# A change to a kernel

A Trainium2 kernel in Tile for eight cores. Each change is traced through the code before it is run; then its result is given, and at the end why.

## The inputs

From the reference program:

~~~python
kernel_name = 'mk_decoder_postln_d1_seqx_r4_e9d6dc'
~~~

The reference program's inputs, by name, type and shape, before any split over the cores:

~~~text
x: bfloat16 [8, 112, 256]
ctx_1024: bfloat16 [8, 375, 256]
L0_attn_qkv_w: bfloat16 [768, 256]
L0_attn_qkv_b: bfloat16 [768]
L0_attn_proj_w: bfloat16 [256, 256]
L0_attn_proj_b: bfloat16 [256]
L0_xattn_ln_gamma: bfloat16 [256]
L0_xattn_ln_beta: bfloat16 [256]
L0_xattn_w_q: bfloat16 [256, 1024]
L0_xattn_w_kv: bfloat16 [256, 2048]
L0_xattn_w_out: bfloat16 [1024, 256]
L0_xattn_b_out: bfloat16 [256]
L0_xattn_gate: bfloat16 [1]
L0_ffn_gate_w: bfloat16 [256, 8]
L0_ffn_ew1: bfloat16 [8, 256, 512]
L0_ffn_ew2: bfloat16 [8, 256, 512]
L0_ffn_ew3: bfloat16 [8, 512, 256]
L0_ffn_sw1: bfloat16 [256, 512]
L0_ffn_sw2: bfloat16 [256, 512]
L0_ffn_sw3: bfloat16 [512, 256]
~~~

## The kernel

This version passes the check below.

~~~python
import math
import numpy as np
import ml_dtypes
import concourse.bass as bass
import concourse.tile as tile
from concourse import mybir
from concourse.replica_groups import get_cc_xor_peer_info
BF = mybir.dt.bfloat16
F32 = mybir.dt.float32
F32R = mybir.dt.float32r
I32 = mybir.dt.int32
ACT = mybir.ActivationFunctionType
ALU = mybir.AluOpType
AX = mybir.AxisListType
ET = mybir.EngineType
EPS = 1e-5
LNEXP = "natural_log_exp_and_others"
SILU = "silu_and_others"
N = 112
HD = 16
KB = 125
P_CAP = 2.0**120
L_SCALE = 2.0**-64
RL_MAX = 35.0
RL_MIN = -80.0
O_MAX = 2.0**96
R_LIM = 1e30
def input_shard_spec():
    return {"ctx_1024": (("core_a", "core_b", "hbm"), None, None)}
def _consts():
    ident = np.eye(128, dtype=np.float32)
    perm = np.zeros((128, 160), np.float32)
    for t in range(2):
        for h in range(2):
            for d in range(16):
                r = h * 16 + d
                perm[t * 32 + r, t * 64 + r] = 1.0
                if d < 8:
                    perm[t * 32 + r + 8, t * 64 + 32 + r] = -1.0
                else:
                    perm[t * 32 + r - 8, t * 64 + 32 + r] = 1.0
    for i in range(32):
        perm[64 + i, 128 + i] = 1.0
    iota = np.tile(np.arange(8, dtype=np.float32)[None, :], (128, 1))
    inv = 1.0 / 10000.0 ** (np.arange(0, HD, 2, dtype=np.float32) / HD)
    fr = np.arange(N, dtype=np.float32)[:, None] * inv[None, :]
    emb = np.concatenate([fr, fr], axis=-1)
    cos = np.tile(np.cos(emb).T, (8, 1))
    sin = np.tile(np.sin(emb).T, (8, 1))
    m0 = ((np.arange(128) % 32) < 16).astype(np.float32)[:, None]
    cb = np.concatenate([ident, perm, iota], axis=1).astype(ml_dtypes.bfloat16)
    cf = np.concatenate([cos, sin, m0, 1.0 - m0], axis=1).astype(np.float32)
    return cb, cf
def kernel(tc, ins, outs):
    nc = tc.nc
    out = outs[0]
    cb_np, cf_np = _consts()
    cb_d = nc.inline_tensor(cb_np, name="cbf")
    cf_d = nc.inline_tensor(cf_np, name="cff")
    V, A, T, G = nc.vector, nc.scalar, nc.tensor, nc.gpsimd
    from contextlib import ExitStack
    with ExitStack() as es:
        P = es.enter_context(tc.tile_pool(name="main", bufs=1))
        PS = es.enter_context(tc.tile_pool(name="ps", bufs=1, space=bass.MemoryType.PSUM))
        psum = PS.tile([128, 8, 512], F32, name="psum")
        def bank(i, shape, dt=F32):
            ap = psum[0 : shape[0], i, :]
            if dt != F32:
                ap = ap.bitcast(dt)
            ap = ap[:, 0 : math.prod(shape[1:])]
            ax = "abcd"[: len(shape) - 1]
            if len(ax) > 1:
                ap = ap.rearrange(f"p ({' '.join(ax)}) -> p {' '.join(ax)}", **dict(zip(ax, shape[1:])))
            return ap
        def sb(shape, dt, nm, **kw):
            return P.tile(shape, dt, name=nm, **kw)
        x, ctx = ins["x"], ins["ctx_1024"]
        es.enter_context(
            tc.manual_schedule(engines={ET.PE, ET.Activation, ET.DVE, ET.Pool, ET.SP})
        )
        wz = sb([128, 512], BF, "wz")
        V.memset(wz[:], 0.0)
        ones = sb([128, 128], BF, "ones")
        V.memset(ones[:], 1.0)
        epsc = sb([128, 2], F32, "epsc")
        V.memset(epsc[:, 0:1], EPS)
        V.memset(epsc[:, 1:2], EPS * EPS / (1.0 + EPS))
        cb = sb([128, 296], BF, "cb")
        cf = sb([128, 226], F32, "cf")
        xs = sb([128, 7, 256], BF, "xs")
        xf = x.rearrange("b n d -> (b n) d").rearrange("(t p) d -> p t d", p=128)
        nc.sync.dma_start(out=xs[:, 0:2, :], in_=xf[:, 0:2, :])
        A.dma_start(out=cb[:], in_=cb_d[:, :])
        pid_s = nc.sync.partition_id()
        wqkv = sb([96, 256], BF, "wqkv")
        bqkv = sb([96, 1], BF, "bqkv")
        wv = ins["L0_attn_qkv_w"].rearrange("(s r) d -> s r d", s=3)
        bv = ins["L0_attn_qkv_b"].rearrange("(s r o) -> s r o", s=3, o=1)
        nc.sync.dma_start(out=wqkv[:], in_=wv[:, bass.ds(pid_s * 32, 32), :])
        A.dma_start(out=xs[:, 2:4, :], in_=xf[:, 2:4, :])
        A.dma_start(out=xs[:, 4:7, :], in_=xf[:, 4:7, :])
        nc.sync.dma_start(out=bqkv[:], in_=bv[:, bass.ds(pid_s * 32, 32), :])
        nc.sync.dma_start(out=cf[:], in_=cf_d[:, :])
        cx = sb([KB, 3, 256], BF, "cx")
        A.dma_start(out=cx[:], in_=ctx[0].rearrange("(p k) d -> p k d", k=3))
        wkv = sb([128, 2, 2048], BF, "wkv")
        wkv_r = ins["L0_xattn_w_kv"].rearrange("(k p) m -> p k m", p=128)
        nc.sync.dma_start(out=wkv[:, :, 0:1024], in_=wkv_r[:, :, 0:1024])
        nc.sync.dma_start(out=wkv[:, :, 1024:2048], in_=wkv_r[:, :, 1024:2048])
        every = sb([N, 8, 256], BF, "every")
        G.memset(every[:], 0.0)
        wp = sb([128, 2, 256], BF, "wp")
        G.dma_start(out=wp[:], in_=ins["L0_attn_proj_w"].rearrange("(k p) m -> p k m", p=128))
        pb = sb([N, 256], BF, "pb")
        G.dma_start(out=pb[:], in_=ins["L0_attn_proj_b"].rearrange("(o d) -> o d", o=1).to_broadcast([N, 256]))
        gb = sb([128, 2, 2], BF, "gb")
        G.dma_start(out=gb[:, 0, :], in_=ins["L0_xattn_ln_gamma"].rearrange("(k p) -> p k", p=128))
        G.dma_start(out=gb[:, 1, :], in_=ins["L0_xattn_ln_beta"].rearrange("(k p) -> p k", p=128))
        xc = sb([N, 256], BF, "xc")
        nc.sync.dma_start(out=xc[:], in_=x[bass.ds(pid_s, 1), :, :].rearrange("o n d -> (o n) d"))
        wq = sb([128, 2, 1024], BF, "wq")
        nc.sync.dma_start(out=wq[:], in_=ins["L0_xattn_w_q"].rearrange("(k p) m -> p k m", p=128))
        wo = sb([128, 8, 256], BF, "wo")
        wo_r = ins["L0_xattn_w_out"].rearrange("(q t r d) m -> t r d q m", t=2, r=2, d=64)
        for t in range(2):
            for r in range(2):
                nc.sync.dma_start(out=wo[t * 64 : (t + 1) * 64].rearrange("d (q r) m -> r d q m", r=2)[r], in_=wo_r[t, r])
        w1 = sb([128, 9, 2, 512], BF, "w1")
        w2 = sb([128, 9, 2, 512], BF, "w2")
        w3 = sb([128, 9, 4, 256], BF, "w3")
        nc.sync.dma_start(out=w1[:, 8], in_=ins["L0_ffn_sw1"].rearrange("(k p) m -> p k m", p=128))
        nc.sync.dma_start(out=w2[:, 8], in_=ins["L0_ffn_sw2"].rearrange("(k p) m -> p k m", p=128))
        nc.sync.dma_start(out=w3[:, 8], in_=ins["L0_ffn_sw3"].rearrange("(k p) m -> p k m", p=128))
        for e0 in range(0, 8, 2):
            for (w, nm) in ((w1, "L0_ffn_ew1"), (w2, "L0_ffn_ew2"), (w3, "L0_ffn_ew3")):
                nc.sync.dma_start(
                    out=w[:, e0 : e0 + 2],
                    in_=ins[nm][e0 : e0 + 2].rearrange("e (k p) m -> p e k m", p=128),
                )
        ident = cb[:, 0:128]
        perm = cb[0:96, 128:288]
        cosT = cf[:, 0:112]
        sinT = cf[:, 112:224]
        A.preload_act_table_set(LNEXP)
        vx = sb([KB, 3, 16, 65], BF, "vx")
        wpp = sb([128, 2, 16, 32], BF, "wpp")
        vv = sb([N, 8, 2, 32], BF, "vv")
        for q in range(2):
            G.tensor_copy(wpp[:, :, :, q * 16 : q * 16 + 16], wp[:].rearrange("p k (j d) -> p k j d", d=16))
        gt = sb([N, 1], BF, "gt")
        G.dma_start(out=gt[:], in_=ins["L0_xattn_gate"].rearrange("(o d) -> o d", o=1).to_broadcast([N, 1]))
        bo = sb([N, 256], BF, "bo")
        G.dma_start(out=bo[:], in_=ins["L0_xattn_b_out"].rearrange("(o d) -> o d", o=1).to_broadcast([N, 256]))
        gw = sb([128, 2, 8], BF, "gw")
        G.dma_start(out=gw[:], in_=ins["L0_ffn_gate_w"].rearrange("(k p) m -> p k m", p=128))
        G.memset(vx[:, :, :, 64:65], 1.0)
        xpb = sb([N, 256], F32, "xpb")
        G.tensor_tensor(xpb[:], xc[:], pb[:], op=ALU.add)
        gwr = sb([128, 2, 8], F32R, "gwr")
        G.tensor_copy(gwr[:], gw[:])
        identf = sb([N, N], F32, "identf")
        G.tensor_copy(identf[:], ident[0:N, 0:N])
        identr = sb([N, N], F32R, "identr")
        G.tensor_copy(identr[:], ident[0:N, 0:N])
        onesr = sb([N, 128], F32R, "onesr")
        G.tensor_copy(onesr[:], ones[0:N, :])
        iota8 = sb([N, 8], F32, "iota8")
        G.tensor_copy(iota8[:], cb[0:N, 288:296])
        gbf = sb([128, 2, 2], F32, "gbf")
        G.tensor_scalar(gbf[:, 0, :], gb[:, 0, :], (1.0 + EPS) ** -0.5, None, op0=ALU.mult)
        G.tensor_copy(gbf[:, 1, :], gb[:, 1, :])
        bad = sb([128, 30], BF, "bad")
        G.memset(bad[:], 0.0)
        dps = bank(5, [128, 512])
        def fill(n, c=512, p=None):
            d = dps if p is None else p
            for _ in range(n):
                T.matmul(d[:, d.shape[1] - c :], lhsT=wz[:, 0 : d.shape[0]], rhs=wz[:, 0:c], start=True, stop=True)
        fill(5)
        xT = sb([128, 2, 896], BF, "xT")
        for u in range(4):
            nt = 2 if u < 3 else 1
            pt = bank(u, [128, 2, 2, 128], BF)
            for j in range(nt):
                for k in range(2):
                    T.transpose(pt[:, k, j, :], xs[:, 2 * u + j, k * 128 : (k + 1) * 128], ident)
            o = xT[:, :, u * 256 : u * 256 + nt * 128].rearrange("p k (j t) -> p k j t", j=nt)
            if u % 2 == 0:
                V.tensor_copy(o, pt[:, :, 0:nt, :])
            else:
                A.copy(o, pt[:, :, 0:nt, :])
        wT = sb([128, 2, 160], BF, "wT")
        pw = [bank(4, [128, 160]), bank(0, [128, 160])]
        for k in range(2):
            T.matmul(pw[k][:], lhsT=wqkv[:, k * 128 : (k + 1) * 128], rhs=perm, start=True, stop=True)
        V.tensor_copy(wT[:, 0], pw[0][:])
        A.copy(wT[:, 1], pw[1][:])
        cT = sb([128, 2, 3, KB], BF, "cT")
        pc = bank(5, [128, 2, 3, 128], BF)
        for b in range(3):
            for k in range(2):
                T.transpose(pc[:, k, b, 0:KB], cx[:, b, k * 128 : (k + 1) * 128], ident[0:KB, 0:KB])
        bq = sb([128, 4], F32, "bq")
        pbq = bank(6, [128, 4])
        for g in range(4):
            for t in range(4):
                T.matmul(pbq[g * 32 : (g + 1) * 32, t : t + 1], lhsT=perm[:, t * 32 : (t + 1) * 32], rhs=bqkv[:], start=True, stop=True)
        A.copy(bq[:], pbq[:])
        A.copy(cT[:], pc[:, :, :, 0:KB])
        wpT = sb([128, 4, 256], F32R, "wpT")
        def wp_tr(a2, bk):
            pw4 = bank(bk, [128, 2, 256], BF)
            for a in (2 * a2, 2 * a2 + 1):
                for k in range(2):
                    T.transpose(pw4[:, a % 2, k * 128 : (k + 1) * 128], wpp[:, k, 4 * a : 4 * a + 4, :].rearrange("p j d -> p (j d)"), ident)
            return pw4
        def qk_proj(bk, col):
            p = bank(bk, [128, 224])
            for k in range(2):
                for g in range(4):
                    T.matmul(
                        p[g * 32 : (g + 1) * 32, :],
                        lhsT=wT[:, k, col : col + 32],
                        rhs=xT[:, k, g * 224 : (g + 1) * 224],
                        start=(k == 0),
                        stop=(k == 1),
                    )
            return p
        def b2(ap):
            return ap.rearrange("p (b n) -> p b n", b=2)
        rot = {}
        def rope_mul(p, t, o):
            r = sb([128, 224], F32, f"rt{t}{o}")
            tab = (cosT, sinT)[o]
            V.scalar_tensor_tensor(b2(r[:]), b2(p[:]), bq[:, 2 * t + o : 2 * t + o + 1], tab[:, None, :].to_broadcast([128, 2, 112]), op0=ALU.add, op1=ALU.mult)
            rot[t, o] = r
        qa_ = qk_proj(7, 0)
        qb_ = qk_proj(0, 32)
        ka_ = qk_proj(1, 64)
        kb_ = qk_proj(2, 96)
        rope_mul(qa_, 0, 0)
        rope_mul(qb_, 0, 1)
        rope_mul(ka_, 1, 0)
        q0 = sb([128, 224], F32, "q0")
        V.tensor_tensor(q0[:], rot[0, 0][:], rot[0, 1][:], op=ALU.add)
        rope_mul(kb_, 1, 1)
        kr = sb([128, 224], F32R, "kr")
        V.tensor_tensor(kr[:], rot[1, 0][:], rot[1, 1][:], op=ALU.add)
        wp0 = wp_tr(0, 6)
        A.activation(wpT[:, 0:2], wp0[:], ACT.Copy, scale=L_SCALE)
        qm = sb([128, 2, 224], F32R, "qm")
        for h in range(2):
            A.activation(qm[:, h, :], q0[:], ACT.Copy, scale=cf[:, 224 + h : 225 + h])
        pv = bank(3, [N, 8, 32])
        T.matmul(pv[:], lhsT=bqkv[:].to_broadcast([96, N]), rhs=perm[:, None, 128:160].to_broadcast([96, 8, 32]), start=True, stop=False)
        for b in range(8):
            for k in range(2):
                T.matmul(pv[:, b, :], lhsT=xT[:, k, b * N : (b + 1) * N], rhs=wT[:, k, 128:160], start=False, stop=(k == 1 and b == 7))
        pvr = pv[:].rearrange("p b (h d) -> p b h d", h=2)
        V.tensor_copy(vv[:, :, :, 0:16], pvr)
        V.tensor_tensor(vv[:, :, :, 16:32], pvr, vv[:, :, :, 0:16], op=ALU.subtract)
        wp1 = wp_tr(1, 5)
        kT = sb([128, 8, 375], BF, "kT")
        pks = {}
        def kevac(m, eng):
            if eng is A:
                A.copy(kT[:, m, :], pks[m][:])
            else:
                eng.tensor_copy(kT[:, m, :], pks[m][:])
        def kprep(m, bk, eng):
            pks[m] = bank(bk, [128, 375])
            for k in range(2):
                T.matmul(pks[m][:], lhsT=wkv[:, k, m * 128 : (m + 1) * 128], rhs=cT[:, k].rearrange("p b t -> p (b t)"), start=(k == 0), stop=(k == 1))
            if eng is not None:
                kevac(m, eng)
        def rfill(n, bk):
            fill(n, 512, bank(bk, [128, 512]))
        pvs = {}
        def vevac(b, hf, eng):
            o = vx[:, b, hf * 8 : hf * 8 + 8, 0:64]
            i_ = pvs[b, hf][:].rearrange("p (h d) -> p h d", h=8)
            if eng is A:
                A.copy(o, i_)
            else:
                eng.tensor_copy(o, i_)
        def vprep(b, hf, bk, eng):
            pvs[b, hf] = bank(bk, [KB, 512])
            for k in range(2):
                T.matmul(pvs[b, hf][:], lhsT=cT[:, k, b, :], rhs=wkv[:, k, 1024 + hf * 512 : 1536 + hf * 512], start=(k == 0), stop=(k == 1))
            if eng is not None:
                vevac(b, hf, eng)
        eg = sb([N, 1], F32, "eg")
        tg = sb([N, 1], F32, "tg")
        def gate_prep():
            eg1 = sb([N, 1], F32, "eg1")
            V.tensor_scalar(eg1[:], eg[:], 1.0, None, op0=ALU.add)
            eg2 = sb([N, 1], F32, "eg2")
            V.reciprocal(eg2[:], eg1[:])
            V.tensor_scalar(tg[:], eg2[:], -2.0, 1.0, op0=ALU.mult, op1=ALU.add)
        flag, tiles = {}, {}
        def chain(safe):
            sfx = "s" if safe else ""
            def t_(shape, dt, nm, **kw):
                if nm not in tiles or kw:
                    tiles[nm] = sb(shape, dt, nm + sfx, **kw)
                return tiles[nm]
            def diag(nm, p):
                dg = t_([N, 4, N], BF, p)
                V.tensor_tensor(dg[:], ident[0:N, None, 0:N].to_broadcast([N, 4, N]), nm[:, :, None].to_broadcast([N, 4, N]), op=ALU.mult)
                return dg
            def stats(r, nm):
                st = t_([N, 6], F32, f"st{nm}")
                V.bn_stats(st[:], r[:])
                ag = t_([N, 2], F32, f"ag{nm}")
                V.bn_aggr(ag[:], st[:])
                return ag
            def centered(r, ag, nm):
                c = t_([N, 256], BF, f"c{nm}")
                V.tensor_scalar(c[:], r[:], ag[:, 0:1], None, op0=ALU.subtract)
                return c
            def rstd_of(ag, eps, nm):
                rs = t_([N, 1], F32, f"rs{nm}")
                ln = t_([N, 1], F32, f"ln{nm}")
                A.activation(ln[:], ag[:, 1:2], ACT.Ln, bias=epsc[0:N, 0:1] if eps == EPS else epsc[0:N, 1:2])
                A.activation(rs[:], ln[:], ACT.Exp, scale=-0.5)
                return rs
            if safe:
                A.preload_act_table_set(LNEXP)
            pT = t_([N, 2, 8, 112], BF, "pT")
            sbank = [7, 0, 1, 6]
            def smatmul(st, g, start):
                for b in range(2):
                    T.matmul(st[:, :, b, :], lhsT=kr[g * 32 : (g + 1) * 32, b * N : (b + 1) * N], rhs=qm[g * 32 : (g + 1) * 32, :, b * N : (b + 1) * N], start=start, stop=(start or b == 1))
            po = None
            rl = t_([128, 2, 224], F32, "rl")
            rc = t_([128, 2, 224], F32, "rc")
            oT = t_([128, 4, 112], F32R, "oT")
            def pvhalf(f):
                for c in range(4):
                    rhs = pT[:, :, 4 * f : 4 * f + 4, :].rearrange("p h b (i a c) -> p c a h (b i)", a=4, c=4)
                    for a in range(4):
                        T.matmul(sm[c * 32 : (c + 1) * 32, a, :, 4 * f : 4 * f + 4, :].rearrange("p h b i -> p h (b i)"), lhsT=ones[0:N, 0:32], rhs=rhs[:, c, a], start=True, stop=True)
                for b in range(4 * f, 4 * f + 4):
                    for h in range(2):
                        pg = pT[:, h, b, :].rearrange("p (i a c) -> p c a i", a=4, c=4)
                        for c in range(4):
                            T.matmul(po[c * 32 : (c + 1) * 32, :, h, b, :], lhsT=vv[:, b, h, :], rhs=pg[:, c], start=True, stop=True)
            def lnhalf(f):
                smv = sm[:, :, :, 4 * f : 4 * f + 4, :].rearrange("p a h b i -> p a h (b i)")
                rlv = rl[:, f].rearrange("p (a h r) -> p a h r", a=4, h=2)
                A.activation(rlv, smv, ACT.Ln, scale=L_SCALE)
                A.activation(rc[:, f], rl[:, f], ACT.Exp, scale=-1.0)
            def ohalf(f):
                oTv = oT[:].rearrange("p a (h b i) -> p a h b i", h=2, b=8)[:, :, :, 4 * f : 4 * f + 4, :].rearrange("p a h b i -> p a h (b i)")
                pov = po[:, :, :, 4 * f : 4 * f + 4, :].rearrange("p a h b i -> p a h (b i)")
                V.tensor_tensor(oTv, pov, rc[:, f].rearrange("p (a h r) -> p a h r", a=4, h=2), op=ALU.mult)
            def expo(g, st):
                pg = pT[:, :, 2 * g : 2 * g + 2, :]
                A.activation(pg, st[:], ACT.Exp, scale=0.25)
                if not safe:
                    V.tensor_scalar(pg, pg, P_CAP, None, op0=ALU.min)
            if safe:
                for g in range(4):
                    s = bank(4 + g % 2, [N, 2, 2, 112])
                    for h in range(2):
                        for b in range(2):
                            T.matmul(s[:, h, b, :], lhsT=qm[g * 32 : (g + 1) * 32, h, b * N : (b + 1) * N], rhs=kr[g * 32 : (g + 1) * 32, b * N : (b + 1) * N], start=True, stop=True)
                    nm = t_([N, 4], BF, f"nma{g}")
                    V.tensor_reduce(nm[:], s[:].rearrange("p h b k -> p (h b) k"), axis=AX.X, op=ALU.max, negate=True)
                    dg = diag(nm, f"dga{g}")
                    st = bank(sbank[g], [N, 2, 2, 112])
                    T.matmul(st[:].rearrange("p h b n -> p (h b n)"), lhsT=ones[0:N, 0:N], rhs=dg[:].rearrange("p j n -> p (j n)"), start=True, stop=False)
                    smatmul(st, g, False)
                    expo(g, st)
                po = bank(2, [128, 4, 2, 8, 7])
                sm = bank(3, [128, 4, 2, 8, 7])
                for f in range(2):
                    pvhalf(f)
                    lnhalf(f)
                    ohalf(f)
            else:
                sts = [bank(sbank[g], [N, 2, 2, 112]) for g in range(4)]
                for b in range(2):
                    for g in range(4):
                        T.matmul(sts[g][:, :, b, :], lhsT=kr[g * 32 : (g + 1) * 32, b * N : (b + 1) * N], rhs=qm[g * 32 : (g + 1) * 32, :, b * N : (b + 1) * N], start=True, stop=True)
                kevac(1, V)
                kprep(2, 4, None)
                expo(0, sts[0])
                kprep(3, 7, None)
                expo(1, sts[1])
                kevac(2, V)
                po = bank(2, [128, 4, 2, 8, 7])
                sm = bank(3, [128, 4, 2, 8, 7])
                pvhalf(0)
                kprep(4, 0, None)
                expo(2, sts[2])
                expo(3, sts[3])
                kevac(3, V)
                lnhalf(0)
                pvhalf(1)
                kprep(5, 4, None)
                ohalf(0)
                lnhalf(1)
                A.activation(eg[:], gt[:], ACT.Exp, scale=2.0)
                A.activation(wpT[:, 2:4], wp1[:], ACT.Copy, scale=L_SCALE)
                kprep(6, 6, None)
                vprep(0, 0, 1, None)
                kevac(4, A)
                kevac(5, A)
                vevac(0, 0, A)
                ohalf(1)
                kevac(6, V)
            if not safe:
                rlf = rl[:].rearrange("p f n -> p (f n)")
                oTf = oT[:].rearrange("p a n -> p (a n)").bitcast(F32)
                fl = sb([128, 4, 448], F32, "fl")
                for c, (src, lim, op) in enumerate(((rlf, RL_MAX, ALU.is_le), (rlf, RL_MIN, ALU.is_ge), (oTf, O_MAX, ALU.is_le), (oTf, -O_MAX, ALU.is_ge))):
                    G.tensor_scalar(fl[:, c], src, lim, 0.0, op0=op, op1=ALU.is_equal)
                G.tensor_tensor(fl[:, 0:2], fl[:, 0:2], fl[:, 2:4], op=ALU.add)
                G.tensor_tensor(fl[:, 0], fl[:, 0], fl[:, 1], op=ALU.add)
                for n in (224, 112, 56, 28, 14):
                    G.tensor_tensor(fl[:, 0, 0:n], fl[:, 0, 0:n], fl[:, 0, n : 2 * n], op=ALU.add)
                G.tensor_copy(bad[:, 0:14], fl[:, 0, 0:14])
            pp = bank(3, [N, 256])
            for a in range(4):
                T.matmul(pp[:], lhsT=oT[:, a, :], rhs=wpT[:, a, :], start=(a == 0), stop=(a == 3))
            if not safe:
                vprep(1, 0, 4, A)
                kprep(7, 5, None)
                vprep(2, 0, 0, None)
                vprep(0, 1, 1, None)
            r1 = t_([N, 256], F32, "r1")
            V.tensor_tensor(r1[:], pp[:], xpb[:], op=ALU.add)
            ag1 = stats(r1, "1")
            rsn = rstd_of(ag1, EPS * EPS / (1.0 + EPS), "n")
            xn = t_([N, 256], BF, "xn")
            c1 = centered(r1, ag1, "1")
            V.tensor_scalar(xn[:], c1[:], rsn[:], None, op0=ALU.mult)
            if not safe:
                vevac(2, 0, A)
                kevac(7, V)
            xnT = t_([128, 2, N], BF, "xnT")
            for k in range(2):
                pxn = bank((2, 3)[k], [128, 128], BF)
                T.transpose(pxn[:, 0:N], xn[:, k * 128 : (k + 1) * 128], ident[0:N, 0:N])
                if k == 0:
                    A.activation(xnT[:, k, :], pxn[:, 0:N], ACT.Identity, scale=gbf[:, 0, k : k + 1], bias=gbf[:, 1, k : k + 1])
                else:
                    V.tensor_scalar(xnT[:, k, :], pxn[:, 0:N], gbf[:, 0, k : k + 1], gbf[:, 1, k : k + 1], op0=ALU.mult, op1=ALU.add)
            if not safe:
                vprep(1, 1, 7, None)
            rs1 = rstd_of(ag1, EPS, "1")
            qT = t_([128, 8, N], BF, "qT")
            if not safe:
                vevac(0, 1, V)
            for u in range(4):
                pq = bank((6, 4, 3, 2)[u], [128, 2, N])
                for m in range(2):
                    mm = 2 * u + m
                    for k in range(2):
                        T.matmul(pq[:, m, :], lhsT=wq[:, k, mm * 128 : (mm + 1) * 128], rhs=xnT[:, k, :], start=(k == 0), stop=(k == 1))
                if u % 2 == 0:
                    A.copy(qT[:, 2 * u : 2 * u + 2, :], pq[:])
                else:
                    V.tensor_copy(qT[:, 2 * u : 2 * u + 2, :], pq[:])
            if not safe:
                vevac(1, 1, V)
                gate_prep()
            rv = t_([N, 16, 1], F32, "rv")
            px = t_([KB, 4, 3, 4, N], BF, "px")
            ring = [0]
            sring = [0, 1, 2, 3]
            dgs = {}
            def smax(G_):
                hf, par = G_ // 2, G_ % 2
                r0 = par * 64
                nm = t_([N, 4], BF, f"nmx{G_}")
                for j in range(4):
                    s = bank(j, [N, 375])
                    T.matmul(s[:], lhsT=qT[r0 : r0 + 64, 4 * hf + j, :], rhs=kT[r0 : r0 + 64, 4 * hf + j, :], start=True, stop=True)
                    V.tensor_reduce(nm[:, j : j + 1], s[:], axis=AX.X, op=ALU.max, negate=True)
                dgs[G_] = diag(nm, f"dgx{G_}")
            def xst(hf, b):
                sts = []
                for par in range(2):
                    st = bank(ring[0] % 4, [KB, 4, N])
                    ring[0] += 1
                    sts.append(st)
                    if safe:
                        T.matmul(st[:], lhsT=ones[0:N, 0:KB], rhs=dgs[2 * hf + par][:], start=True, stop=False)
                for j in range(4):
                    for par in range(2):
                        r0 = par * 64
                        T.matmul(
                            sts[par][:, j, :],
                            lhsT=kT[r0 : r0 + 64, 4 * hf + j, b * KB : (b + 1) * KB],
                            rhs=qT[r0 : r0 + 64, 4 * hf + j, :],
                            start=not safe,
                            stop=(not safe or j == 3),
                        )
                for par in range(2):
                    A.activation(px[:, 2 * hf + par, b], sts[par][:], ACT.Exp, scale=0.125)
            pvos = {}
            def xpv(G_, blks):
                hf, par = G_ // 2, G_ % 2
                if G_ not in pvos:
                    pvos[G_] = bank((6, 4, 5, 7)[G_], [N, 4, 65])
                pvo = pvos[G_]
                for b in blks:
                    for j in range(4):
                        T.matmul(pvo[:, j, :], lhsT=px[:, G_, b, j, :], rhs=vx[:, b, hf * 8 + 2 * j + par, :], start=(b == 0 and j == 0), stop=(b == 2 and j == 3))
                if 2 not in blks:
                    return
                V.reciprocal(rv[:, 4 * G_ : 4 * G_ + 4, :], pvo[:, :, 64:65])
                ob = t_([N, 4, 64], BF, f"ob{G_}")
                V.tensor_tensor(ob[:], pvo[:, :, 0:64], rv[:, 4 * G_ : 4 * G_ + 4, :].to_broadcast([N, 4, 64]), op=ALU.mult)
                return ob
            def xtr(G_, ob, eng=None):
                pot = bank((6, 4, 0, 1)[G_], [128, 2, 128], BF)
                for k in range(2):
                    T.transpose(pot[:, k, 0:N], ob[:, 2 * k : 2 * k + 2, :].rearrange("p j d -> p (j d)"), ident[0:N, 0:N])
                ot = t_([128, 2, N], BF, f"ot{G_}")
                if eng is A:
                    A.copy(ot[:], pot[:, :, 0:N])
                else:
                    V.tensor_copy(ot[:], pot[:, :, 0:N])
                return ot
            def xout(G_, ot):
                hf, par = G_ // 2, G_ % 2
                for k in range(2):
                    T.matmul(pout[:], lhsT=ot[:, k, :], rhs=wo[:, (2 * hf + k) * 2 + par, :], start=(G_ == 0 and k == 0), stop=(G_ == 3 and k == 1))
            def xwo(G_, ob):
                xout(G_, xtr(G_, ob))
            if safe:
                for G_ in range(4):
                    smax(G_)
            xst(0, 0)
            xst(0, 1)
            if not safe:
                vprep(2, 1, 5, V)
            x1 = t_([N, 256], F32, "x1")
            V.tensor_scalar(x1[:], r1[:], ag1[:, 0:1], rs1[:], op0=ALU.subtract, op1=ALU.mult)
            xb1 = t_([N, 256], F32, "xb1")
            V.scalar_tensor_tensor(xb1[:], bo[:], tg[:], x1[:], op0=ALU.mult, op1=ALU.add)
            xst(0, 2)
            xpv(0, (0,))
            xpv(1, (0,))
            xst(1, 0)
            xpv(0, (1,))
            xpv(1, (1,))
            xst(1, 1)
            ob0 = xpv(0, (2,))
            ob1 = xpv(1, (2,))
            xst(1, 2)
            xpv(2, (0,))
            xpv(3, (0,))
            xpv(2, (1,))
            ob2 = xpv(2, (2,))
            xpv(3, (1,))
            ob3 = xpv(3, (2,))
            ot0 = xtr(0, ob0, A)
            ot1 = xtr(1, ob1, A)
            ot2 = xtr(2, ob2, A)
            pout = bank(6, [N, 256])
            xout(0, ot0)
            ot3 = xtr(3, ob3)
            xout(1, ot1)
            xout(2, ot2)
            xout(3, ot3)
            if not safe:
                rvf = rv[:].rearrange("p h o -> p (h o)")
                hi = sb([N, 16], F32, "hi")
                G.tensor_scalar(hi[:], rvf, R_LIM, None, op0=ALU.is_le)
                lo = sb([N, 16], F32, "lo")
                G.tensor_scalar(lo[:], rvf, 1.0 / R_LIM, None, op0=ALU.is_ge)
                ok = sb([N, 16], F32, "ok")
                G.tensor_tensor(ok[:], hi[:], lo[:], op=ALU.mult)
                G.tensor_scalar(bad[0:N, 14:30], ok[:], 0.0, None, op0=ALU.is_equal)
            r2 = t_([N, 256], F32, "r2")
            V.scalar_tensor_tensor(r2[:], pout[:], tg[:], xb1[:], op0=ALU.mult, op1=ALU.add)
            ag2 = stats(r2, "2")
            rs2 = rstd_of(ag2, EPS, "2")
            A.preload_act_table_set(SILU)
            if not safe:
                d = bank(0, [128, 512])
                fill(7, 512, d)
            x2b = t_([N, 256], BF, "x2b")
            c2 = centered(r2, ag2, "2")
            V.tensor_scalar(x2b[:], c2[:], rs2[:], None, op0=ALU.mult)
            px2 = bank(7, [128, 2, 128], BF)
            x2T = t_([128, 2, N], BF, "x2T")
            for k in range(2):
                T.transpose(px2[:, k, 0:N], x2b[:, k * 128 : (k + 1) * 128], ident[0:N, 0:N])
            V.tensor_copy(x2T[:], px2[:, :, 0:N])
            x2 = t_([N, 256], F32, "x2")
            V.tensor_scalar(x2[:], r2[:], ag2[:, 0:1], rs2[:], op0=ALU.subtract, op1=ALU.mult)
            x2R = t_([128, 2, N], F32R, "x2R")
            we = t_([N, 8], F32, "we")
            def gate_tr():
                px2f = bank(6, [128, 2, N])
                for k in range(2):
                    T.transpose(px2f[:, k, :], x2[:, k * 128 : (k + 1) * 128], identf[:])
                A.copy(x2R[:], px2f[:])
            def gate_top(plg):
                lg = t_([N, 8], F32, "lg")
                V.tensor_copy(lg[:], plg[:])
                m8 = t_([N, 8], F32, "m8")
                V.max(m8[:], lg[:])
                i8 = t_([N, 8], mybir.dt.uint32, "i8")
                V.max_index(i8[:], m8[:], lg[:])
                dd = t_([N, 1], F32, "dd")
                V.tensor_tensor(dd[:], m8[:, 0:1], m8[:, 1:2], op=ALU.subtract)
                i8f = t_([N, 8], F32, "i8f")
                V.tensor_copy(i8f[:], i8[:])
                return i8f, dd
            def gate_w(i8f, th):
                p12 = t_([N, 2], F32, "p12")
                (V if safe else G).tensor_scalar(p12[:, 0:1], th[:], 0.5, 0.5, op0=ALU.mult, op1=ALU.add)
                (V if safe else G).tensor_scalar(p12[:, 1:2], th[:], -0.5, 0.5, op0=ALU.mult, op1=ALU.add)
                wa = t_([N, 8], F32, "wa")
                (V if safe else G).tensor_scalar(wa[:], iota8[:], i8f[:, 0:1], p12[:, 0:1], op0=ALU.is_equal, op1=ALU.mult)
                wb = t_([N, 8], F32, "wb")
                (V if safe else G).tensor_scalar(wb[:], iota8[:], i8f[:, 1:2], p12[:, 1:2], op0=ALU.is_equal, op1=ALU.mult)
                (V if safe else G).tensor_tensor(we[:], wa[:], wb[:], op=ALU.add)
            order = [8] + list(range(8))
            if safe:
                tiles.pop("sg")
                tiles.pop("hh")
                tiles.pop("accn")
            hhs = {}
            acc = [x2]
            def up(i, mid=None):
                e = order[i]
                parts = [(0, 4)] if i < 8 else [(0, 2), (2, 4)]
                sg = t_([128, 4, N], BF, "sg", bufs=2)
                hh = t_([128, 4, N], BF, "hh", bufs=4)
                for (p, (m0, m1)) in enumerate(parts):
                    xu = x2w[:, i - 7] if i >= 7 else x2T
                    bk = (i + p) % 3
                    h1 = bank(bk, [128, m1 - m0, N])
                    h2 = bank(3 + bk, [128, m1 - m0, N])
                    for (h_, w_, x_) in ((h1, w1, x2T), (h2, w2, xu)):
                        for m in range(m0, m1):
                            for k in range(2):
                                T.matmul(h_[:, m - m0, :], lhsT=w_[:, e, k, m * 128 : (m + 1) * 128], rhs=x_[:, k, :], start=(k == 0), stop=(k == 1))
                    A.activation(sg[:, m0:m1], h1[:], ACT.Silu)
                    if mid is not None:
                        mid()
                    V.tensor_tensor(hh[:, m0:m1], h2[:], sg[:, m0:m1], op=ALU.mult)
                hhs[i] = hh
            x2w = t_([128, 2, 2, N], BF, "x2w")
            def gate_bc():
                dgw = t_([N, 2, 128], F32R, "dgw")
                V.tensor_tensor(dgw[:], ident[0:N, None, :].to_broadcast([N, 2, 128]), we[:, 6:8, None].to_broadcast([N, 2, 128]), op=ALU.mult)
                return dgw
            def gate_x(dgw, bk):
                pwb = bank(bk, [128, 320])
                pw_ = pwb[:, 0:256].rearrange("p (e t) -> p e t", e=2)
                T.matmul(pw_, lhsT=onesr[:], rhs=dgw[:], start=True, stop=True)
                if not safe:
                    T.matmul(pwb[0:1, 256:286], lhsT=ones[:, 0:1], rhs=bad[:], start=True, stop=True)
                V.tensor_tensor(x2w[:], x2T[:, None, :, :].to_broadcast([128, 2, 2, N]), pw_[:, :, None, 0:N].to_broadcast([128, 2, 2, N]), op=ALU.mult)
                return pwb
            def down_mm(i):
                pe = bank(6 + i % 2, [N, 256])
                for k in range(4):
                    T.matmul(pe[:], lhsT=hhs[i][:, k, :], rhs=w3[:, order[i], k, :], start=(k == 0), stop=(k == 3))
                return pe
            def down_acc(i, pe):
                e = order[i]
                na = t_([N, 256], F32, "accn", bufs=2) if i < 6 else t_([N, 256], F32R, "accr")
                if e == 8:
                    V.tensor_tensor(na[:], pe[:], acc[0][:], op=ALU.add)
                else:
                    V.scalar_tensor_tensor(na[:], pe[:], we[:, e : e + 1], acc[0][:], op0=ALU.mult, op1=ALU.add)
                acc[0] = na
            def down(i):
                down_acc(i, down_mm(i))
            up(0)
            gate_tr()
            up(1)
            plg = bank(7, [N, 8])
            for k in range(2):
                T.matmul(plg[:], lhsT=x2R[:, k, :], rhs=gwr[:, k, :], start=(k == 0), stop=(k == 1))
            i8f, dd = gate_top(plg)
            up(2)
            th = t_([N, 1], F32, "th")
            A.activation(th[:], dd[:], ACT.Tanh, scale=0.5)
            down(0)
            gate_w(i8f, th)
            up(3)
            pe1 = down_mm(1)
            up(4)
            down_acc(1, pe1)
            dgw = gate_bc()
            down(2)
            up(5)
            down(3)
            pwb = gate_x(dgw, 1)
            if not safe:
                fs = sb([1, 1], F32, "fs")
                V.tensor_reduce(fs[:], pwb[0:1, 256:286], axis=AX.X, op=ALU.add)
                fi = sb([1, 1], I32, "fi")
                V.tensor_copy(fi[:], fs[:])
                flag["fi"] = fi
            up(6)
            down(4)
            up(7)
            down(5)
            up(8)
            down(6)
            A.preload_act_table_set(LNEXP)
            pe = bank(7, [N, 256])
            for i in (7, 8):
                for k in range(4):
                    T.matmul(pe[:], lhsT=hhs[i][:, k, :], rhs=w3[:, order[i], k, :], start=(i == 7 and k == 0), stop=False)
            T.matmul(pe[:], lhsT=identr[:], rhs=acc[0][:], start=False, stop=True)
            acc[0] = pe
            if not safe:
                flag["r"] = nc.values_load(
                    flag["fi"][:],
                    engines=[ET.PE, ET.Activation, ET.DVE],
                    min_val=0,
                    max_val=100000,
                    skip_runtime_bounds_check_because="a count of rows, only compared with zero",
                )
            ag3 = stats(acc[0], "3")
            rs3 = rstd_of(ag3, EPS, "3")
            c3 = centered(acc[0], ag3, "3")
            V.tensor_scalar(y[:], c3[:], rs3[:], None, op0=ALU.mult)
        kprep(0, 4, A)
        kprep(1, 2, None)
        y = sb([N, 256], BF, "y")
        chain(False)
        with tc.If(flag["r"] > 0, preferred_fallthrough_block=False):
            chain(True)
        parts = ((1, 6), (6, 8))
        with tc.collective(replica_groups=[list(range(8))], shared_outs=[every[:]], sems=2) as cc:
            for arm in tc.SwitchCoreId([ET.Pool], n=128):
                r = arm.logical % 8
                if r == 0:
                    cc.wait_entry_barrier(synchronizes=[])
                    for sem, (a, b) in zip(cc.sems, parts):
                        total = sum(bin(get_cc_xor_peer_info(arm.logical ^ q, q).peer_dma_mask).count("1") for q in range(a, b))
                        cc.wait_inc(sem, total, acquire=[every[:, a:b]])
                else:
                    to = get_cc_xor_peer_info(arm.logical, r)
                    cc.remote_dma(
                        every[:, r, :],
                        y[:],
                        remote_sem=[sem for sem, (a, b) in zip(cc.sems, parts) if a <= r < b][0],
                        pid=to.peer_pid,
                        routing_id=to.peer_routing_id,
                        dma_engine_mask=to.peer_dma_mask,
                    )
        nc.sync.dma_start(out=out[0], in_=y[:])
        for eng, (a, b) in zip((nc.sync, A), parts):
            eng.dma_start(out=out[a:b].rearrange("b n d -> n b d"), in_=every[:, a:b, :])
~~~

## The check

Each version is built for the chip and then run in the instruction-level simulator with its race detector on. The run must end, and the outputs must be finite and agree with the reference within bounds. A version can fail by a data race, a semaphore race, a deadlock, NaN or inf, wrong values, a read of memory that it has not written, or a refusal by the build. The simulator fills memory that was never written with NaN and refuses most reads of bytes that still belong to an earlier tile. Tile gives a tile its slot at its first write; tiles of one tag take their slots in the order in which the code first writes them, while other ready work may be reordered; a deadlock over slots is found when the kernel is built.

## Change 1, to the kernel above

~~~diff
--- before.py
+++ after.py
@@ -113,9 +113,10 @@
         G.dma_start(out=wp[:], in_=ins["L0_attn_proj_w"].rearrange("(k p) m -> p k m", p=128))
         pb = sb([N, 256], BF, "pb")
         G.dma_start(out=pb[:], in_=ins["L0_attn_proj_b"].rearrange("(o d) -> o d", o=1).to_broadcast([N, 256]))
-        gb = sb([128, 2, 2], BF, "gb")
-        G.dma_start(out=gb[:, 0, :], in_=ins["L0_xattn_ln_gamma"].rearrange("(k p) -> p k", p=128))
-        G.dma_start(out=gb[:, 1, :], in_=ins["L0_xattn_ln_beta"].rearrange("(k p) -> p k", p=128))
+        gbc = sb([N, 256], BF, "gbc")
+        G.dma_start(out=gbc[:], in_=ins["L0_xattn_ln_gamma"].rearrange("(o d) -> o d", o=1).to_broadcast([N, 256]))
+        brow = sb([1, 256], BF, "brow")
+        G.dma_start(out=brow[:], in_=ins["L0_xattn_ln_beta"].rearrange("(o d) -> o d", o=1))
         xc = sb([N, 256], BF, "xc")
         nc.sync.dma_start(out=xc[:], in_=x[bass.ds(pid_s, 1), :, :].rearrange("o n d -> (o n) d"))
         wq = sb([128, 2, 1024], BF, "wq")
@@ -155,6 +156,8 @@
         G.dma_start(out=gw[:], in_=ins["L0_ffn_gate_w"].rearrange("(k p) m -> p k m", p=128))
         G.memset(vx[:, :, :, 64:65], 1.0)
         xpb = sb([N, 256], F32, "xpb")
+        gam = sb([N, 256], F32, "gam")
+        G.tensor_scalar(gam[:], gbc[:], (1.0 + EPS) ** -0.5, None, op0=ALU.mult)
         G.tensor_tensor(xpb[:], xc[:], pb[:], op=ALU.add)
         gwr = sb([128, 2, 8], F32R, "gwr")
         G.tensor_copy(gwr[:], gw[:])
@@ -166,9 +169,6 @@
         G.tensor_copy(onesr[:], ones[0:N, :])
         iota8 = sb([N, 8], F32, "iota8")
         G.tensor_copy(iota8[:], cb[0:N, 288:296])
-        gbf = sb([128, 2, 2], F32, "gbf")
-        G.tensor_scalar(gbf[:, 0, :], gb[:, 0, :], (1.0 + EPS) ** -0.5, None, op0=ALU.mult)
-        G.tensor_copy(gbf[:, 1, :], gb[:, 1, :])
         bad = sb([128, 30], BF, "bad")
         G.memset(bad[:], 0.0)
         dps = bank(5, [128, 512])
@@ -318,6 +318,11 @@
                 c = t_([N, 256], BF, f"c{nm}")
                 V.tensor_scalar(c[:], r[:], ag[:, 0:1], None, op0=ALU.subtract)
                 return c
+            def scale_tr(p, c, rs, nm, start):
+                dg = t_([N, N], BF, f"dgr{nm}")
+                V.tensor_scalar(dg[:], ident[0:N, 0:N], rs[:], None, op0=ALU.mult)
+                for k in range(2):
+                    T.matmul(p[:, k, :], lhsT=c[:, k * 128 : (k + 1) * 128], rhs=dg[:], start=(start and k == 0), stop=(k == 1))
             def rstd_of(ag, eps, nm):
                 rs = t_([N, 1], F32, f"rs{nm}")
                 ln = t_([N, 1], F32, f"ln{nm}")
@@ -433,20 +438,18 @@
             V.tensor_tensor(r1[:], pp[:], xpb[:], op=ALU.add)
             ag1 = stats(r1, "1")
             rsn = rstd_of(ag1, EPS * EPS / (1.0 + EPS), "n")
-            xn = t_([N, 256], BF, "xn")
-            c1 = centered(r1, ag1, "1")
-            V.tensor_scalar(xn[:], c1[:], rsn[:], None, op0=ALU.mult)
+            c1 = t_([N, 256], BF, "c1")
+            V.scalar_tensor_tensor(c1[:], r1[:], ag1[:, 0:1], gam[:], op0=ALU.subtract, op1=ALU.mult)
+            xnT = t_([128, 2, N], BF, "xnT")
+            pxn = bank(2, [128, 2, N])
+            for k in range(2):
+                T.matmul(pxn[:, k, :], lhsT=brow[0:1, k * 128 : (k + 1) * 128], rhs=ones[0:1, 0:N], start=(k == 0), stop=False)
+            scale_tr(pxn, c1, rsn, "1", False)
             if not safe:
                 vevac(2, 0, A)
+            V.tensor_copy(xnT[:], pxn[:])
+            if not safe:
                 kevac(7, V)
-            xnT = t_([128, 2, N], BF, "xnT")
-            for k in range(2):
-                pxn = bank((2, 3)[k], [128, 128], BF)
-                T.transpose(pxn[:, 0:N], xn[:, k * 128 : (k + 1) * 128], ident[0:N, 0:N])
-                if k == 0:
-                    A.activation(xnT[:, k, :], pxn[:, 0:N], ACT.Identity, scale=gbf[:, 0, k : k + 1], bias=gbf[:, 1, k : k + 1])
-                else:
-                    V.tensor_scalar(xnT[:, k, :], pxn[:, 0:N], gbf[:, 0, k : k + 1], gbf[:, 1, k : k + 1], op0=ALU.mult, op1=ALU.add)
             if not safe:
                 vprep(1, 1, 7, None)
             rs1 = rstd_of(ag1, EPS, "1")
@@ -459,7 +462,7 @@
                     mm = 2 * u + m
                     for k in range(2):
                         T.matmul(pq[:, m, :], lhsT=wq[:, k, mm * 128 : (mm + 1) * 128], rhs=xnT[:, k, :], start=(k == 0), stop=(k == 1))
-                if u % 2 == 0:
+                if u % 2 == 1:
                     A.copy(qT[:, 2 * u : 2 * u + 2, :], pq[:])
                 else:
                     V.tensor_copy(qT[:, 2 * u : 2 * u + 2, :], pq[:])
@@ -584,14 +587,11 @@
             if not safe:
                 d = bank(0, [128, 512])
                 fill(7, 512, d)
-            x2b = t_([N, 256], BF, "x2b")
             c2 = centered(r2, ag2, "2")
-            V.tensor_scalar(x2b[:], c2[:], rs2[:], None, op0=ALU.mult)
-            px2 = bank(7, [128, 2, 128], BF)
+            px2 = bank(7, [128, 2, N])
             x2T = t_([128, 2, N], BF, "x2T")
-            for k in range(2):
-                T.transpose(px2[:, k, 0:N], x2b[:, k * 128 : (k + 1) * 128], ident[0:N, 0:N])
-            V.tensor_copy(x2T[:], px2[:, :, 0:N])
+            scale_tr(px2, c2, rs2, "2", True)
+            V.tensor_copy(x2T[:], px2[:])
             x2 = t_([N, 256], F32, "x2")
             V.tensor_scalar(x2[:], r2[:], ag2[:, 0:1], rs2[:], op0=ALU.subtract, op1=ALU.mult)
             x2R = t_([128, 2, N], F32R, "x2R")
~~~

### Trace

1. The hunks in order:
   - Loads: `gb` goes. `gbc` [112,256] bf16 and `brow` [1,256] bf16 come from gamma and beta on the Pool queue.
   - Pool: `gam` [112,256] fp32 is made before `xpb`.
   - Pool: `gbf` goes.
   - New `scale_tr`: tiles `dgr1` and `dgr2` [112,112] bf16, two matmuls into `p[:, k, :]`.
   - First norm: `xn` goes. `c1` now holds (r1 − mean)·gam. `pxn` is one fp32 [128,2,112] view of bank 2, and bank 3 is no longer used there. `kevac(7, V)` moves behind the `xnT` copy.
   - `qT`: the parity of the copy engine flips.
   - Second norm: `x2b` goes. `px2` becomes fp32 [128,2,112] in bank 7, fed by `scale_tr`.

2. Who writes the new operands? `gbc[:]` is filled by a broadcast DMA of the same form as `pb`, over all 112 rows and 256 columns. `brow` is one row of 256 elements, and only `brow[0:1, ...]` is read. The next Pool use, `G.tensor_scalar(gam[:], gbc[:], ...)`, is SBUF to SBUF, so the no-PSUM rule for GpSimd is met. Its DMA wait depends only on the DMA, and Tile emits it. `gam` is read much later, on DVE, through a tracked tile. All names exist before `chain(False)`. Nothing printed still reads `gb`, `gbf`, `xn` or `x2b`.

3. Is the algebra kept? Before, xnT[d,n] = (r1[n,d] − mean[n])·rsn[n]·gamma[d]·(1+EPS)^−0.5 + beta[d]. Now c1[n,d] = (r1 − mean)·gam[d], because gamma lies along the free axis and is broadcast over rows. A matmul computes `lhsT.T @ rhs`. With `lhsT=c[:, k*128:(k+1)*128]` [112,128] and `rhs=dg` [112,112], the result at (d,n) is sum_m c1[m,d]·dg[m,n] = c1[n,d]·rsn[n]. The beta matmul has lhsT [1,128] and rhs [1,112] of ones, giving beta[d] in every column. The sum is the old value. For `px2` there is neither gamma nor beta before or after, so x2T = c2·rs2 transposed, as before.

4. Do the written bits carry the four matmuls into bank 2? `pxn` uses 2·112 = 224 fp32 of 512, so it fits one bank.
   - Beta, k=0: `start=True` clears the bits of the whole bank over all four quadrants (M=128) and writes columns 0..111.
   - Beta, k=1: `start=False`. Columns 112..223 have clear bits, so it overwrites and sets them.
   - `scale_tr`, start False, k=0: columns 0..111 have set bits, so it adds. k=1 adds on 112..223 and carries stop.
   
   No matmul with start touches bank 2 between these. The PE order has `vprep(0, 1, 1, None)` before the beta pair and `vprep(1, 1, 7, None)` after, in banks 1 and 7. The sums are right.

5. The same question for `px2` with `start=True`. At k=0 `(start and k == 0)` is true: bank 7 is cleared and columns 0..111 are written. At k=1 start is false and columns 112..223 have clear bits, so they are overwritten. Had k=1 also started, k=0 would on the chip have lost only bits, not data, by the PSUM page. Both halves are complete before `V.tensor_copy(x2T[:], px2[:])`. No stale value is added.

6. Could the two row heights collide in bank 2? The beta matmul contracts over 1 row and `scale_tr` over 112 rows, both starting at partition 0. The PSUM hazard is between different row tiles running at once into one bank. These two share the first row group, so they are not the disjoint row strips that the hazard needs. PE matmuls also start and complete in program order by the TensorE page of the Trainium skill. Moreover, `scale_tr` waits for `dg`, which waits for the statistics. This closes.

7. Who owned banks 2 and 7 before?
   - Bank 2 held `po`. Its last reader is `ohalf(1)` on DVE, whose `oT` the `pp` matmuls consume, so the beta matmuls after `pp` on PE are ordered. In the safe chain the same `ohalf` precedes `pp`.
   - After `pxn`, bank 2 is written by `pq` at u=3. That matmul reads `xnT`, which is produced by the DVE copy that reads all of `pxn`.
   - Bank 7 held `pvos[3]`, read by the reciprocal and the multiply that make `ob3`. `r2` is downstream of `ob3`, so `px2` follows it.
   - `plg` and `down_mm(1)` come after the copy and overlap it in the tracked tile.

8. Does moving `kevac(7, V)` form a cycle? DVE order is `r1`, stats, `c1`, `dgr1`, the `xnT` copy, `kevac(7)`, `vevac(0,1)`. The copy waits for PE's `scale_tr`, and PE has only `vprep(2,0,0)`, `vprep(0,1,1)` and beta ahead of it. Bank 0 for `vprep(2,0,0)` needs `kevac(4, A)`; bank 1 needs `vevac(0, 0, A)`; bank 5 for `kprep(7)` needs `kevac(5, A)` and the earlier `wp1` read. All are ahead of `rsn` on ACT. `vevac(2, 0, A)` follows `rsn` and waits only for `vprep(2,0,0)`. Nothing on PE before the copy waits for `kevac(7)`. The next writer of bank 5 is `vprep(2, 1, 5, V)`, later than it. No cycle.

9. Flipped `qT` copies: u=0 and u=2 on DVE (banks 6, 3), u=1 and u=3 on ACT (banks 4, 2). All four slices 2u..2u+1 are still written: 0-1, 2-3, 4-5, 6-7. Before u=1, bank 4 was emptied by `vprep(1, 0, 4, A)`. `xst(0, 1)` reuses banks 2 and 3 only after reads that Tile tracks. On DVE `vevac(0, 1, V)` comes first and waits for a PE product issued earlier. This closes.

10. Operand legality. `scalar_tensor_tensor` reads `r1` and `gam`, both SBUF fp32 from partition 0, with an fp32 [112,1] scalar. Both inputs start in the same quadrant, so the DVE hang clause does not apply. `dgr` takes bf16 identity and an fp32 scalar. Matmul operands are all bf16 with fp32 output, 112 columns, M=128. The PSUM copies read one PSUM input each. New tiles total 512+512+1024+224+224 = 2496 bytes per partition, less about 1048 removed; growth is small.

11. Tile reuse in the safe chain: `t_` finds `c1`, `dgr1`, `dgr2` and `xnT` in `tiles` and rewrites them wholly before reading. `brow`, `gam` and `ones` persist. `c1` is requested once per chain; `centered` now serves only "2" and "3". No unwritten read arises.

12. Precision. The diagonal rounds rs to bf16, a relative error of up to about 2^-8 common to one row, while `c` is bf16 as before. Earlier the product was rounded per element at the same order. `x2` for the residual and the gate stays fp32, so the top-two choice is unchanged by this. `x1` still uses fp32 `rs1`. A per-row 0.2 to 0.4 percent error in attention queries and in FFN input is of bf16 size. Could a zero of the diagonal meet an infinity and spread NaN? Only when a row is already non-finite, and the unsafe chain's flag covers its large values by a rerun.

13. Weighing. The riskiest new access is the accumulation into bank 2 from the beta matmuls and `scale_tr`; `start=(k == 0)` on the first, with False everywhere after, closes it. The remaining risk is the tolerance for the bf16 diagonal. The forecast is that the version passes.

Verdict before the run: it passes the check (chance of passing: 88 in 100).

### Result

The version passed the check.

## Why change 1 passed

A near version read memory that it had not written, or went out of bounds:

~~~text
concourse.bass_interp.WorkerFailure: Worker process crashed during simulation: 1 (exit code 1), 2 (exit code 1), 3 (exit code 1), 4 (exit code 1), 5 (exit code 1), 6 (exit code 1), 7 (exit code 1), 8 (exit code 1)
Worker 1 raised RuntimeError: Attempt to read data for sbuf tensor vx_167 (id: 27) accessed memory that's partially uninitialized
(The other workers' errors are in this exception's `raised`, and on stderr.)
~~~

From that version to this one:

~~~diff
--- before.py
+++ after.py
@@ -447,6 +447,8 @@
             scale_tr(pxn, c1, rsn, "1", False)
             if not safe:
+                vevac(2, 0, A)
+            V.tensor_copy(xnT[:], pxn[:])
+            if not safe:
                 kevac(7, V)
-            V.tensor_copy(xnT[:], pxn[:])
             if not safe:
                 vprep(1, 1, 7, None)
~~~

The easiest place to break was the reordering around the `xnT` evacuation. The near version lacks `vevac(2, 0, A)`. That call is the only writer of `vx[:, 2, 0:8, 0:64]`: `vprep(2, 0, 0, None)` merely puts the product in bank 0, and every other `vevac` fills another block or half. `G.memset(vx[:, :, :, 64:65], 1.0)` covers only the 65th column.

`xpv(0, (2,))` and `xpv(1, (2,))` take `rhs=vx[:, b, hf * 8 + 2 * j + par, :]` with b=2, hf=0. They read heads 0 to 7 of block 2, columns 0 to 64, of which 64 would be unwritten. The simulator refused this as a partly uninitialized read of `vx_167`. The message names the tensor, not the instruction, but no other call in the code reads these elements of `vx`.

In the passing version the call stands on ACT before `V.tensor_copy(xnT[:], pxn[:])`. It also empties bank 0 before `xst(0, 0)` takes that bank.

The other delicate place, bank 2, holds because only the first beta matmul has `start=True`. The PSUM page of the Trainium skill gives the rule: a matmul without that flag overwrites where the bit is clear and adds where it is set.

On a chip. No chip run of this version is shown, and a pass in the simulator leaves that open.

The trace in hindsight. The forecast was right. Steps 4 and 8 decided it: the flags in bank 2, and the order of evacuations around `xnT`. Step 8 notes that `vevac(2, 0, A)` "waits only for `vprep(2,0,0)`", yet the trace never says that this call is the sole writer of block 2, heads 0 to 7, which the near version shows to matter.

Step 8 is false in two details. PE has more than it lists ahead of `scale_tr`: `vprep(1, 0, 4, A)` and `kprep(7, 5, None)` come there too. And `kevac(5, A)` empties bank 4, which `kprep(5, 4, None)` filled and `vprep(1, 0, 4, A)` takes next; for `kprep(7)` bank 5 needs only the `wp1` read. Both of these reads stand on ACT ahead of `rsn`, so the conclusion of no cycle holds. Step 12 says too much in "the top-two choice is unchanged by this": that covers `dgr2`, while the rounding in `dgr1` reaches `x2` through `qT` and `r2`. The 1048 bytes of step 10 are right: `gb` 8, `gbf` 16, `xn` 512 and `x2b` 512. The pass settles the tolerance doubt of steps 12 and 13 for these inputs.

To carry over. When a diff moves or regroups evacuation calls, list each block of the destination tile with the one call that writes it, and check that every block is still written before the matmul that reads it.
